# A change to a kernel

A Trainium2 kernel in raw Bass. Each change is traced through the code before it is run; then its result is given, and at the end why.

## The inputs

From the reference program:

~~~python
kernel_name = 'mk_flamingo_gated_d4_seqx_r8_a0c88b'
~~~

The reference program's inputs, by name, type and shape:

~~~text
x: float32 [8, 256, 128]
ctx_1024: float32 [8, 256, 128]
g_xattn: float32 [4]
g_ffn: float32 [4]
L0_xattn_random_features: float32 [8, 32]
L0_ffn_W_qkv: float32 [128, 384]
L0_ffn_b_qkv: float32 [384]
L0_ffn_W_gate: float32 [128, 8]
L0_ffn_b_gate: float32 [8]
L0_ffn_W_experts: float32 [8, 128, 128]
L0_ffn_b_experts: float32 [8, 128]
L1_xattn_Wq: float32 [128, 512]
L1_xattn_Wkv: float32 [128, 1024]
L1_xattn_Wout: float32 [512, 128]
L1_xattn_bout: float32 [128]
L1_ffn_w_router: float32 [128, 8]
L1_ffn_fc1_w: float32 [8, 128, 256]
L1_ffn_fc2_w: float32 [8, 128, 128]
L1_ffn_gate_w: float32 [128, 256]
L1_ffn_up_w: float32 [128, 256]
L1_ffn_down_w: float32 [256, 128]
L2_xattn_Wq: float32 [128, 128]
L2_xattn_bq: float32 [128]
L2_xattn_Wk: float32 [128, 128]
L2_xattn_bk: float32 [128]
L2_xattn_Wv: float32 [128, 128]
L2_xattn_bv: float32 [128]
L2_xattn_Wo: float32 [128, 128]
L2_xattn_bo: float32 [128]
L2_ffn_shared_w1: float32 [128, 512]
L2_ffn_shared_b1: float32 [512]
L2_ffn_shared_w2: float32 [512, 128]
L2_ffn_shared_b2: float32 [128]
L2_ffn_router_w: float32 [128, 8]
L2_ffn_router_b: float32 [8]
L2_ffn_exp_w1: float32 [8, 128, 512]
L2_ffn_exp_b1: float32 [8, 512]
L2_ffn_exp_w2: float32 [8, 512, 128]
L2_ffn_exp_b2: float32 [8, 128]
L3_xattn_Wq: float32 [128, 128]
L3_xattn_bq: float32 [128]
L3_xattn_Wk: float32 [128, 128]
L3_xattn_bk: float32 [128]
L3_xattn_Wv: float32 [128, 128]
L3_xattn_bv: float32 [128]
L3_xattn_Wo: float32 [128, 128]
L3_xattn_bo: float32 [128]
L3_ffn_sim_matrix: float32 [128, 16]
L3_ffn_gates: float32 [16]
L3_ffn_q_proj: float32 [16, 128, 128]
L3_ffn_k_proj: float32 [16, 128, 128]
L3_ffn_v_proj: float32 [16, 128, 128]
L3_ffn_o_proj: float32 [16, 128, 128]
~~~

## The kernel

This version passes the check below. Parts that the changes do not touch are left out, as marked.

~~~python
from contextlib import ExitStack
import numpy as np
import concourse.bass as bass
from concourse import mybir
F32, BF16 = mybir.dt.float32, mybir.dt.bfloat16
ACT = mybir.ActivationFunctionType
ALU = mybir.AluOpType
AX = mybir.AxisListType
NB, T, D = 8, 256, 128
P = 128
NT = T // P
H, HD = 16, 8
PAD = 32
HG = P // PAD
NG = H // HG
M_RF = 32
H1, HD1 = 8, 64
E8, E16 = 8, 16
PARTS = 3
# ... lines 20 to 26 stand in the diff
PACK3 = [("router1", E8), ("fc1", E8 * 2 * D), ("fc2", E8 * D), ("gate_w", 2 * D), ("up_w", 2 * D), ("down_w", 2 * D),
         ("wq2", D), ("wk2", D), ("wv2", 128), ("wo2", 128),
# ... lines 29 to 61 left out
    return sum(n for _, n in pack)
class Counter:
    def __init__(self, sem):
        self.sem, self.total = sem, 0
class Signal:
    def __init__(self, counter, steps):
        self.counter, self.base = counter, counter.total
        counter.total += steps
    def at(self, n):
        return self.counter.sem, self.base + n
    def one(self):
        return self.counter.sem, 1
    def landed(self):
        return self.counter.sem, 16
class Chain:
    def __init__(self, signal):
        self.done, self.n = signal, 0
# ... lines 79 to 87 left out
class Shared:
    def __init__(self, nc, ctx):
        self.nc, self.ctx = nc, ctx
        self.sems, self.bufs, self.w = {}, {}, {}
        self.block_ctx, self.first, self.last, self.lasting = ExitStack(), None, None, -1
        self.psum = [ctx.enter_context(nc.psum_tensor(f"bank{i}", [P, 512], F32)) for i in range(8)]
    def sb(self, name, shape, dtype=F32):
        if name not in self.bufs:
            self.bufs[name] = self.ctx.enter_context(self.nc.sbuf_tensor(name, shape, dtype))
        return self.bufs[name]
# ... lines 98 to 101 left out
        return self.nc.tensor.transpose(out, tile, self.w["ident"])
    def lasting_sem(self, name):
        sem = self.ctx.enter_context(self.nc.semaphore(name))
        self.lasting = max(self.lasting, sem.num)
        return sem
    def sem(self, name, steps):
        if name not in self.sems:
            sem = self.block_ctx.enter_context(self.nc.semaphore(name))
            self.first = sem.num if self.first is None else min(self.first, sem.num)
            self.last = sem.num if self.last is None else max(self.last, sem.num)
            self.sems[name] = Counter(sem)
        return Signal(self.sems[name], steps)
    def end_block(self):
        assert self.first > self.lasting
        self.nc.all_engine_barrier(sems_to_clear=range(self.first, self.last + 1))
        self.block_ctx.close()
        self.sems, self.first, self.last = {}, None, None
class Workspace:
    def __init__(self, k, side):
        self.whole = k.sb(f"work{side}", [P, 4 * NG, T])
        self.kT, self.qT, self.oT, self.extra = (self.whole[:, i * NG:(i + 1) * NG, :] for i in range(4))
        self.work = self.extra.rearrange("p (u j) t -> p u j t", j=NT)
# ... lines 124 to 139 stand in the diff
        self.o = self.oT.rearrange("p (j c) t -> p j (c t)", j=NT)
        self.work = k.sb("top_work", [P, 2, NT, T])
        self.p, self.pT = k.sb("top_p", [P, 2, NT, T])[:, :, :, :], k.sb("top_pT", [P, 2, NT, T])[:, :, :, :]
class Units:
    def units(self, first, count, rounds, tail, closing):
        self.first, self.count, self.rounds = first, count, rounds
# ... lines 146 to 149 left out
    def at(self, s, lag, r):
        u, rest = divmod(s - self.first - r, self.rounds)
        return u - lag if s >= self.first and rest == 0 and 0 <= u - lag < self.count else -1
# ... lines 153 to 157 left out
        self.ring = 1 if self.banks[0] is self.banks[1] else 2
        self.work, self.rest = buf.work, k.sb("top_rest", [P, NT, T])
# ... lines 160 to 238 left out
    def __init__(self, k, side, tag, x, bank):
        self.k, self.x, self.bank = k, x, bank
        self.y, self.yT = k.sb(f"y{side}", [P, NT, D]), k.sb(f"yT{side}", [P, T])
        self.stats, self.mv = k.sb(f"ln_stats{side}", [P, NT, 6]), k.sb(f"ln_mv{side}", [P, NT, 2])
        self.var, self.rstd = k.sb(f"ln_var{side}", [P, NT]), k.sb(f"ln_rstd{side}", [P, NT])
        n = f"ln{side}{tag}_"
        self.chain = Chain(k.sem(n + "dve", 4))
        self.var_ready, self.rstd_ready = k.sem(n + "var_ready", 1), k.sem(n + "rstd_ready", 1)
        self.y_ready, self.turned, self.yT_ready = k.sem(n + "y_ready", 2), k.sem(n + "turned", 2), k.sem(n + "yT_ready", 1)
# ... lines 248 to 257 left out
    def dve_scale(self, dve, before=None):
# ... lines 259 to 276 left out
    RING = 4
    def __init__(self, k, side, x, ctxT, ctx_tok, banks, load, start=None):
        self.name = "performer"
        self.k, self.x, self.ctxT, self.ctx_tok, self.banks, self.load, self.start = k, x, ctxT, ctx_tok, banks, load, start
# ... lines 281 to 283 left out
        self.qf, self.kf, self.q1 = work.qT, work.kT, work.extra
# ... lines 285 to 287 left out
        self.oT = work.oT
# ... lines 289 to 293 left out
        self.q1_ready = k.sem(n + "q1", 16)
        self.a_ps, self.a_copied, self.a_masked = k.sem(n + "a_ps", 16), k.sem(n + "a_copied", 16), k.sem(n + "a_masked", 8)
        self.pv_done, self.oT_copied, self.back = k.sem(n + "pv", 8), k.sem(n + "oT", 4), k.sem(n + "back", 8)
# ... lines 297 to 313 left out
                nc.tensor.matmul(out[g], w["hsum"][:, g * P:(g + 1) * P], self.ksq, start=False,
                                 stop=True).then_inc(*self.proj_ready.one())
# ... lines 316 to 409 left out
            nc.gpsimd.tensor_tensor(v, v, self.k.w["tri"].unsqueeze(1).unsqueeze(1).broadcast_to([P, 2, 2, P]),
                                    ALU.mult).then_inc(*self.a_masked.one())
# ... lines 412 to 444 left out
class HeadsStart(Units):
    def __init__(self, k, side, layer, x, ctxT, banks, tops, before):
        self.name = f"start{layer}"
        self.k, self.x, self.ctxT, self.banks, self.layer, self.tops, self.before = k, x, ctxT, banks, layer, tops, before
# ... lines 449 to 454 stand in the diff
    def pe(self, pe, s):
        nc, w, b, L = self.k.nc, self.k.w, self.banks, self.layer
        if s == 0:
            self.before.wait_banks(pe)
            nc.tensor.matmul(b[2][:, 0:T], w[f"wk{L}"], self.ctxT[:, :], start=True, stop=True).then_inc(*self.proj.one())
# ... lines 460 to 466 left out
        if s == 2:
            pe.wait_ge(*self.ln.yT_ready.at(1))
            nc.tensor.matmul(b[1][:, 0:T], w[f"wq{L}"], self.ln.yT[:, :], start=True, stop=True).then_inc(*self.proj.one())
    def act(self, act, s):
# ... lines 471 to 477 stand in the diff
        if s == 1:
# ... lines 479 to 485 stand in the diff
        if s == 0:
            v = self.tops.heads_v
            self.k.nc.gpsimd.memset(v[:, :, :, HD:HD + 1], 1.0).then_inc(*self.padded.one())
# ... lines 489 to 494 stand in the diff
        if s == 1:
            self.ln.dve_scale(dve)
class HeadsTop(TopSelect):
    def __init__(self, k, layer, banks, tops, topk, before, previous=None, start=None):
        self.name = f"heads{layer}"
        self.previous, self.start = previous, start
        self.k, self.banks, self.topk, self.tops, self.before = k, banks, topk, tops, before
        buf = TopSpace(k)
        self.v, self.p, self.oT = tops.heads_v, buf.p, buf.oT
        self.pT = [buf.pT[:, u, :, :] for u in range(2)] + tops.pT3
        self.nmax = k.sb("top_nmax", [P, H, NT])
# ... lines 506 to 524 stand in the diff
            for u in range(self.ring):
                self.score(pe, u)
        u = self.at(s, 0, 2) + self.ring
        if self.ring <= u < H:
# ... lines 529 to 543 left out
    def pe_pv(self, pe, u):
        g = u // HG
        pe.wait_ge(*self.pT_copied.at(u + HG))
        if g >= 2:
            pe.wait_ge(*self.oT_copied.at(g - 1))
        elif u == 0 and self.previous is not None:
            pe.wait_ge(*self.previous.o_ready.at(self.previous.count))
        for kt in range(NT):
            for i in range(HG):
                mm = self.k.nc.tensor.matmul(self.banks[3][PAD * i:PAD * (i + 1), (g % 2) * T:(g % 2 + 1) * T],
# ... lines 554 to 566 stand in the diff
        u = self.at(s, 2, 0)
        if u >= 0 and u % HG == HG - 1:
            g = u // HG
            act.wait_ge(*self.pv_done.at(g + 1))
            if g == 0 and self.before is not None:
                act.wait_ge(*self.before.back.at(NT))
            self.k.nc.scalar.activation(self.oT[:, g, :], self.banks[3][:, (g % 2) * T:(g % 2 + 1) * T],
# ... lines 574 to 599 stand in the diff
            if u >= 0:
                yield from self.select(dve, u, r)
class HeadsEnd(Units):
    def __init__(self, k, side, layer, x, bank, gate, tops=None, gated=None):
        self.name = f"end{layer}"
        self.tops, self.gated = tops, gated
        self.k, self.x, self.bank, self.layer, self.gate = k, x, bank, layer, gate
        self.oT = TopSpace(k).oT
        self.o, self.otT = k.sb(f"y{side}", [P, NT, D]), k.sb(f"yT{side}", [P, T])
        self.rden = k.sb("top_rden", [P, NT, H])
        n = "end_"
        self.chain = Chain(k.sem(n + "dve", 3))
        self.back, self.o_ready, self.o_turned = k.sem(n + "back", 2), k.sem(n + "o", 2), k.sem(n + "o_turned", 1)
        self.otT_ready, self.out_ps = k.sem(n + "otT", 1), k.sem(n + "out", 1)
        self.units(5, 0, 1, 0, 0)
    def cuts(self, s):
        return 1 if s < NT or s == 4 else 0
    def pe(self, pe, s):
        nc, w, b, L = self.k.nc, self.k.w, self.bank, self.layer
# ... lines 619 to 662 left out
class PlainHeads(Units):
    RING = 4
    def __init__(self, k, side, layer, x, ctxT, banks, tag, gate=None, router=None, before=None, start=None, gated=None):
        self.name = f"heads{layer}"
        self.gated = gated
        self.k, self.x, self.banks, self.layer, self.gate = k, x, banks, layer, gate
        self.before, self.start = before, start
        self.order = "kqv" if ctxT is None else "kvq"
        self.ln = LayerNorm(k, side, tag, x, banks[0])
# ... lines 672 to 678 stand in the diff
        self.rden, self.o = k.sb(f"att_rden{side}", [P, NT, H]), self.ln.y
        self.otT = self.ln.yT
        n = f"att{side}_"
        self.chain = Chain(k.sem(n + "dve", 2 if gate is None else 3))
        self.proj, self.proj_copied = k.sem(n + "proj", 3), k.sem(n + "proj_copied", 3)
        self.scores, self.max_ready, self.exp_done = k.sem(n + "scores", 16), k.sem(n + "max", 16), k.sem(n + "exp", 16)
# ... lines 685 to 691 stand in the diff
        if u == 0:
# ... lines 693 to 704 stand in the diff
        return early if s == 0 else self.order[len(early):] if s == 2 else ""
    def project(self, pe, what):
        nc, w, b, L = self.k.nc, self.k.w, self.banks, self.layer
        if what == "k":
# ... lines 709 to 722 left out
    def pe(self, pe, s):
        nc, w, b, L = self.k.nc, self.k.w, self.banks, self.layer
# ... lines 725 to 732 left out
        for what in self.projected(s):
# ... lines 734 to 801 left out
    def act(self, act, s):
        nc, b, L = self.k.nc, self.banks, self.layer
        if s == 1:
            self.ln.act(act)
        for what in self.projected(s):
            act.wait_ge(*self.proj.at(self.order.index(what) + 1))
            if what == "v":
# ... lines 809 to 822 stand in the diff
            if u >= 2:
                act.wait_ge(*self.pT_ps.at(u - 1))
            for j in range(NT):
                e = nc.scalar.activation(self.p[:, u % 2, j, :], b[u % 2][:, j * T:(j + 1) * T], ACT.Exp,
                                         bias=self.nmax[:, u, j:j + 1])
            e.then_inc(*self.exp_done.one())
        u = self.at(s, 2, 0)
        if u >= 0:
            act.wait_ge(*self.pT_ps.at(u + 1))
            if u >= 4:
                act.wait_ge(*self.pv_done.at(u // HG))
            nc.scalar.activation(self.pT[u % 4], b[2][:, :].rearrange("p (k t) -> p k t", k=NT), ACT.Copy).then_inc(*self.pT_copied.one())
        u = self.at(s, 3, 0)
        if u >= 0 and u % HG == HG - 1:
            g = u // HG
            act.wait_ge(*self.pv_done.at(g + 1))
            nc.scalar.activation(self.oT[:, g, :], b[3][:, (g % 2) * T:(g % 2 + 1) * T], ACT.Copy).then_inc(*self.oT_copied.one())
# ... lines 840 to 860 stand in the diff
            if self.gated is not None:
                dve.wait_ge(*self.gated.chain.done.at(1))
# ... lines 863 to 885 left out
    def __init__(self, k, side, x, ctxT, banks, tops, before, weights=None, wide=None):
        self.name = "start1"
        self.wide = wide
        self.k, self.x, self.ctxT, self.banks, self.tops, self.before, self.weights = k, x, ctxT, banks, tops, before, weights
        self.ln = LayerNorm(k, side, "d", x, banks[0])
        n = "start_"
        self.proj, self.proj_copied, self.padded = k.sem(n + "proj", 10), k.sem(n + "proj_copied", 6), k.sem(n + "padded", 1)
        self.units(3, 0, 1, 0, 0)
# ... lines 894 to 951 left out
    def __init__(self, k, banks, tops, before, previous=None, start=None):
        self.name = "wide"
        self.previous, self.start = previous, start
        self.k, self.banks, self.tops, self.before = k, banks, tops, before
        buf = TopSpace(k)
# ... lines 957 to 960 left out
        self.scores, self.max_ready, self.exp_done = k.sem(n + "scores", 8), k.sem(n + "max", 8), k.sem(n + "exp", 8)
        self.p_ready, self.pT_ps, self.pT_copied = k.sem(n + "p", 8), k.sem(n + "pT_ps", 8), k.sem(n + "pT", 8)
        self.pv_done, self.rden_ready, self.o_ready = k.sem(n + "pv", 8), k.sem(n + "rden", 8), k.sem(n + "o", 8)
# ... lines 964 to 1041 left out
    def __init__(self, k, side, x, banks, gate):
        self.name = "end1"
        self.k, self.x, self.banks, self.gate = k, x, banks, gate
        self.o = TopSpace(k).o
        self.otT = Workspace(k, side).kT.rearrange("p (j a) (b t) -> p j (a b) t", j=NT, t=P)
        n = "end_"
        self.chain = Chain(k.sem(n + "dve", 1))
        self.back, self.otT_ready, self.out_ps = k.sem(n + "back", 2), k.sem(n + "otT", 2), k.sem(n + "out", 1)
        self.units(3, 0, 1, 0, 0)
# ... lines 1051 to 1083 left out
    def __init__(self, k, side, x, bank, gate, rest, tops=None, mix=None):
        self.name = "end1"
        self.tops, self.mix = tops, mix
        self.k, self.x, self.bank, self.gate = k, x, bank, gate
        self.o, self.otT = TopSpace(k).o, rest.rearrange("p (j a) (b t) -> p j (a b) t", j=NT, t=P)
        n = "end_"
        self.chain = Chain(k.sem(n + "dve", 1))
        self.back, self.otT_ready, self.out_ps = k.sem(n + "back", 2), k.sem(n + "otT", 2), k.sem(n + "out", 1)
        self.units(4, 0, 1, 0, 0)
# ... lines 1093 to 1128 left out
    def __init__(self, k, side, tag, kind, lhsT, weight, bias, bank, t_bank=None):
        self.k, self.kind, self.lhsT, self.weight, self.bias, self.bank, self.t_bank = k, kind, lhsT, weight, bias, bank, t_bank
        self.nmax, self.sum = k.sb(f"rt_nmax{side}", [P, NT]), k.sb(f"rt_sum{side}", [P, NT])
# ... lines 1132 to 1142 left out
        self.comb_ready = k.sem(n + "comb", 1)
# ... lines 1144 to 1204 left out
        comb, chosen = self.comb[:, :, 0:E8], self.wk[:, :, 0:E8]
# ... lines 1206 to 1225 left out
    def __init__(self, k, side, x, out, att, banks, gate, stored=None):
        self.name = "linear"
        self.stored = stored
        self.k, self.x, self.out, self.att, self.banks, self.gate = k, x, out, att, banks, gate
        self.yT, self.rt = att.ln.yT, att.rt
# ... lines 1231 to 1235 left out
        self.parts = E8 // self.PART
# ... lines 1237 to 1240 left out
        j, part = divmod(u, self.parts)
# ... lines 1242 to 1306 left out
class WeightedSum:
    def __init__(self, k, side, tag, comb, acc, part):
        self.k, self.comb, self.acc, self.part = k, comb, acc, part
        n = f"sum{side}{tag}_"
        self.taken, self.added = k.sem(n + "taken", 9), k.sem(n + "added", 8)
    def act_first(self, y):
        self.k.nc.scalar.activation(self.acc[:, :, :], y, ACT.Copy).then_inc(*self.taken.one())
    def act_expert(self, act, e, y):
        if e >= 2:
            act.wait_ge(*self.added.at(e - 1))
        for j in range(NT):
            ins = self.k.nc.scalar.activation(self.part[:, e % 2, j, :], y[:, j * D:(j + 1) * D], ACT.Copy,
                                              scale=self.comb[:, j, e:e + 1])
# ... lines 1320 to 1326 left out
class GatedExperts(Units):
    def __init__(self, k, side, x, banks, gate):
        self.name = "gated"
        self.k, self.x, self.banks, self.gate = k, x, banks, gate
        self.ln = LayerNorm(k, side, "a", x, banks[0])
# ... lines 1332 to 1338 stand in the diff
        self.hT_ready, self.y_ps = k.sem(n + "hT", 10), k.sem(n + "y_ps", 9)
        self.N = 2 + E8
        self.units(3, self.N, 1, 3, 1)
    def wait_banks(self, pe):
        pe.wait_ge(*self.hT_ready.at(self.N))
        pe.wait_ge(*self.sum.taken.at(E8 + 1))
# ... lines 1345 to 1436 left out
        self.k, self.x, self.bank, self.gate = k, x, bank, gate
        self.ln = LayerNorm(k, side, "a", x, bank)
        self.rt = Router(k, side, "a", "top", self.ln.yT, "router1", None, bank)
        self.th, self.hT = rest[:, 0, :], rest[:, 1:3, :]
        self.sum = WeightedSum(k, side, "a", self.rt.comb, rest[:, 3, :].rearrange("p (j d) -> p j d", j=NT),
                               rest[:, 4:6, :].rearrange("p e (j d) -> p e j d", j=NT))
# ... lines 1443 to 1543 left out
class GeluExperts(Units):
    SLOTS = 3
    def __init__(self, k, side, tag, x, banks, gate, w2_slots, slots_free=None):
# ... lines 1547 to 1550 left out
        self.k, self.x, self.banks, self.gate = k, x, banks, gate
        self.ln = LayerNorm(k, side, tag, x, banks[0])
# ... lines 1553 to 1559 stand in the diff
        self.N = 1 + E8
        self.units(3, self.N, 2, 4, 1)
    def wait_banks(self, pe):
        pe.wait_ge(*self.hT_ready.at(self.N * FF2))
        pe.wait_ge(*self.sum.taken.at(E8 + 1))
# ... lines 1565 to 1648 left out
    def sync(self, sp):
# ... lines 1650 to 1652 left out
        for u in range(self.N):
# ... lines 1654 to 1658 left out
            sp.dma_start(self.w2_slots[u % self.SLOTS], self.k.experts_dram[:, (self.N + u) * n:(self.N + u + 1) * n]).then_inc(*self.w2_in[u % self.SLOTS].landed())
class MixedAttention(Units):
    SUM = 6
    def __init__(self, k, side, x, batch, bank, gate):
        self.name = "mixed"
        self.k, self.x, self.batch, self.bank, self.gate = k, x, batch, bank, gate
# ... lines 1665 to 1667 left out
        self.m8, self.none, self.ngm = k.sb("mix_m8", [P, NT, 8]), k.sb("mix_none", [P, NT]), k.sb("mix_ngm", [P, NT])
# ... lines 1669 to 1676 stand in the diff
        n = "mix_"
# ... lines 1678 to 1680 left out
        self.turned, self.wT_ready, self.parts_ready = k.sem(n + "turned", 1), k.sem(n + "wT", 1), k.sem(n + "parts", 4)
        self.wb_ps, self.wb_ready, self.z_ready = k.sem(n + "wb_ps", 8), k.sem(n + "wb", 8), k.sem(n + "z", 8)
        self.qkv_ps, self.qkv_copied = k.sem(n + "qkv_ps", 2), k.sem(n + "qkv", 3)
        self.scores, self.max_ready, self.exp_done, self.p_ready = k.sem(n + "scores", 1), k.sem(n + "max", 1), k.sem(n + "exp", 2), k.sem(n + "p", 2)
        self.pT_ps, self.pT_copied, self.o_ps, self.o_copied = k.sem(n + "pT_ps", 1), k.sem(n + "pT", 1), k.sem(n + "o_ps", 1), k.sem(n + "o", 1)
        self.zo2_ready, self.out_ps, self.x_done = k.sem(n + "zo2", 8), k.sem(n + "out", 1), k.sem(n + "x_done", 2)
# ... lines 1687 to 1918 left out
    def __init__(self, *args):
        super().__init__(*args)
        self.zp_ready, self.zo_ready = self.k.sem("mix_zp", 2), self.k.sem("mix_zo", 6)
        self.home = [*self.k.psum[0:7], self.bank]
        self.v_bank, self.s_bank, self.t_bank = self.k.psum[4:7]
        self.steps = 13
# ... lines 1925 to 2070 left out
    def __init__(self, k, i, tops, weights=None, load_here=False, rest=None, mix=None, loads=None, wide=None):
        self.k, self.batch, b = k, i, k.psum[0:4]
        self.load_here = load_here
        x, self.ctxT, self.load = k.x[i % 3], k.ctxT[i % 3], k.sem("load", 48) if load_here else loads and loads.load
        att = PlainHeads(k, "P", 0, k.x_in, None, b, "b", router=("prob", "gate0", "bgate0"))
        self.linear = LinearExperts(k, "P", k.x_in, x, att, b, 4, mix and mix.stored)
        self.start = WideStart(k, "P", x, self.ctxT, b, tops, self.linear, weights, wide)
        self.stages = [Performer(k, "P", k.x_in, self.ctxT, k.ctx_tok, b, self.load, rest and rest.start), att, self.linear, self.start]
# ... lines 2079 to 2082 left out
    def __init__(self, k, i, first=None, rest=None):
        self.k, self.batch, self.load, self.first, self.rest = k, i, k.sem("load", 48), first, rest
# ... lines 2085 to 2098 left out
    def __init__(self, k, i, tops=None, gated=None):
        self.end = HeadsEnd(k, "M", 3, k.x[i % 3], k.psum[7], 3, tops, gated)
        kind = MixedAttentionInManyBanks if i == NB - 1 else MixedAttention
        self.mix = kind(k, "M", k.x[i % 3], i, k.psum[7], 7)
        self.stages = [self.end, self.mix]
# ... lines 2104 to 2106 left out
    def __init__(self, k, dram, weights_in):
        self.k, self.dram, self.weights_in = k, dram, weights_in
# ... lines 2109 to 2114 left out
    def __init__(self, k, top_banks, tops, before, previous=None, start=None):
        self.top = WideTop(k, top_banks, tops, before, previous, start)
        self.stages = [self.top]
class Chunk2(Chunk):
    def __init__(self, k, i, tops):
        x, ctxT, b = k.x[i % 3], k.ctxT[i % 3], k.psum[0:4]
        self.end, gated = WideEnd(k, "P", x, b, 1), GatedExperts(k, "P", x, b, 5)
        self.gelu = GeluExperts(k, "P", "c", x, b, 6, tops.spare)
        self.stages = [self.end, gated, PlainHeads(k, "P", 2, x, ctxT, b, "b", gate=2, before=gated), self.gelu,
                       HeadsStart(k, "P", 3, x, ctxT, b, tops, self.gelu)]
# ... lines 2125 to 2127 left out
    def __init__(self, k, i, tops=None, mix=None):
        x, spare = k.x[i % 3], k.sb("mix_rest", [P, 8, T])
        self.end = WideEndInOneBank(k, "M", x, k.psum[7], 1, k.sb("mix_z", [P, E16, T])[:, 0:4, :], tops, mix)
        self.gated = GatedInOneBank(k, "M", x, k.psum[7], 5, spare)
        self.stages = [self.end, self.gated]
class RestOfChunk2(Chunk):
    def __init__(self, k, i, tops, start, slots_free, gated):
        x, ctxT, b = k.x[i % 3], k.ctxT[i % 3], k.psum[0:4]
        self.gelu = GeluExperts(k, "P", "a", x, b, 6, tops.spare, slots_free)
        self.start = HeadsStart(k, "P", 3, x, ctxT, b, tops, self.gelu)
        self.stages = [PlainHeads(k, "P", 2, x, ctxT, b, "b", gate=2, start=start, gated=gated), self.gelu, self.start]
# ... lines 2139 to 2141 left out
    def __init__(self, k, top_banks, tops, before, previous=None, start=None):
        self.top = HeadsTop(k, 3, top_banks, tops, 32, before, previous, start)
        self.stages = [self.top]
# ... lines 2145 to 2201 left out
def flamingo(nc, dram):
    with ExitStack() as ctx:
# ... lines 2204 to 2231 left out
        k.bq_scaled = {f"bq{L}": k.sb(f"bq{L}_scaled", [P, 1]) for L in (0, 2, 3)}
        all_ctx, sq = k.sb("mix_wb", [P, E16, T]), k.tops[0].whole
# ... lines 2234 to 2240 stand in the diff
            "simn_in", "simn", "load")}
        preset, chain = setup_sems["preset"], Chain(Signal(Counter(setup_sems["dve"]), 2))
        least_ready, least_row, least1_ready, least_bc = (setup_sems[n] for n in ("least", "least_row", "least1", "least_bc"))
        g_ps, gates_ps, gates_th, simsq_ready, sim_ps, simn_in, simn_ready = (
            setup_sems[n] for n in ("g_ps", "gates_ps", "gates_th", "simsq", "sim_ps", "simn_in", "simn"))
        lg, pr_both = k.sb("mix_lg", [P, NT, E16 + 6]), [k.sb(f"rt_pr{side}", [P, NT, E8 + 6]) for side in "PM"]
        combP, parts = k.sb("rt_combP", [P, NT, P]), k.sb("mix_parts", [P, NT, P], BF16)
        heads_v = k.sb("att_vP", [P, NT, H, PAD])
        with nc.Block() as block:
            @block.sync
            def _(sp):
                sp.dma_start(ctx16, dram["ctx"].rearrange("(p n) d -> p (n d)", p=P)).then_inc(all_ctx_in, 16)
                sp.dma_start(row[:, :], dram["rows"]).then_inc(rows_in, 16)
                for name, pack in FIRST:
                    sp.dma_start(k.bufs[name][:, :], dram[name]).then_inc(weights_in[name], 16)
                load_batch(k, sp, 0, Signal(Counter(setup_sems["load"]), 48))
                sp.wait_ge(setup_sems["load"], 3 * 16)
                for name, pack in FIRST:
# ... lines 2259 to 2264 stand in the diff
                    nc.gpsimd.memset(pr[:, :, E8:], SENT).then_inc(preset, 1)
                nc.gpsimd.memset(combP[:, :, E8:E8 + 1], 1.0).then_inc(preset, 1)
                nc.gpsimd.memset(combP[:, :, E8 + 1:], 0.0).then_inc(preset, 1)
# ... lines 2268 to 2274 stand in the diff
            def _(dve):
# ... lines 2276 to 2281 left out
                v.tensor_reduce(least1[:, :], k.psum[0][0:1, 0:P], AX.X, ALU.min).then_inc(least1_ready, 1)
                dve.wait_ge(least_bc, 1)
# ... lines 2284 to 2292 left out
                for L in (0, 2, 3):
                    v.tensor_scalar(k.bq_scaled[f"bq{L}"][:, :], k.w[f"bq{L}"], HD ** -0.5, None, ALU.mult)
            @block.tensor
            def _(pe):
                pe.wait_ge(weights_in["const"], 16)
# ... lines 2298 to 2309 stand in the diff
                nc.scalar.activation(k.ident16[:, :], k.w["ident"], ACT.Copy)
                nc.scalar.activation(k.part_rows16[:, :], k.w["part_rows"], ACT.Copy)
                act.wait_ge(g_ps, 1)
                nc.scalar.activation(k.tg[:, :], k.psum[2][:, 0:8], ACT.Tanh)
                act.wait_ge(gates_ps, 1)
                nc.scalar.activation(th[:, :], k.psum[3][:, 0:E16], ACT.Tanh, scale=0.5).then_inc(gates_th, 1)
# ... lines 2316 to 2324 left out
        wide, rest, mix, loads = None, None, None, None
        lanes, syncs = {"Q": [], "P": [], "M": []}, []
        for i in range(2, NB):
            first = FirstOfChunk2(k, i - 1, wide and wide.top, mix and mix.mix)
# ... lines 2329 to 2346 left out
def kernel(**inputs):
# ... lines 2348 to 2360 left out
    hsum = np.zeros((NG, HG, HD, NG, HG, PAD), f)
    for g in range(NG):
        for h in range(HG):
            rf[g, h, :, g, h, :] = a["L0_xattn_random_features"]
# ... lines 2365 to 2371 stand in the diff
        "part_rows": np.concatenate([np.tile(np.eye(E16, dtype=f), (PARTS, 1)), np.zeros((P - PARTS * E16, E16), f)]),
# ... lines 2373 to 2403 left out
    dram = {n[3:]: nc.dram_tensor(n, v.shape, F32, kind="ExternalInput").ap() for n, v in arrays.items()}
    dram["out"] = nc.dram_tensor("out_x", (NB * T, D), F32, kind="ExternalOutput").ap()
# ... lines 2406 to 2408 left out
~~~

## The check

Each version is built for the chip and then run in the instruction-level simulator with its race detector on. The run must end, and the outputs must be finite and agree with the reference within bounds. A version can fail by a data race, a semaphore race, a deadlock, NaN or inf, wrong values, a read of memory that it has not written, or a refusal by the build. The simulator fills memory that was never written with NaN and refuses most reads of bytes that still belong to an earlier tile.

## Change 1, to the kernel above

~~~diff
--- before.py
+++ after.py
@@ -20,7 +20,7 @@
 FF2 = 4
 SENT, GONE = -1.0e38, -3.0e38
 RF_SCALE = float(D) ** -0.25
-CONST = [("ident", 128), ("tri", 128), ("ones", 128), ("hsum", NG * 128), ("head_rows", H), ("group_rows", HG), ("group_eps", HG), ("part_rows", E16),
+CONST = [("ident", 128), ("tri", 128), ("hsum", NG * 128), ("head_rows", H), ("group_rows", HG), ("group_eps", HG), ("part_rows", E16),
          ("sim", E16), ("bq0", 1), ("bk0", 1), ("bq2", 1), ("bk2", 1), ("bq3", 1), ("bk3", 1)]
 PACK1 = [("rf", NG * 128), ("wq0", D), ("wk0", D), ("wv0", 128), ("gate0", E8), ("exp0", E8 * D), ("bias0", D)]
 PACK2 = [("wq1", H1 * HD1), ("wk1", H1 * HD1), ("wv1", H1 * HD1), ("wo1", 4 * D)]
@@ -124,16 +124,39 @@
         self.part = self.oT[:, 0:2, :].rearrange("p e (j d) -> p e j d", j=NT)
         self.v = k.sb(f"att_v{side}", [P, NT, H, PAD])
         self.p, self.pT = k.sb(f"att_p{side}", [P, 2, NT, T])[:, :, :, :], k.sb(f"att_pT{side}", [P, 2, NT, T])[:, :, :, :]
+LANDED = 2 * PARTS * 16
+def split(k, pool, source, parts, done, first):
+    k.nc.gpsimd.tensor_tensor(source, source, parts[:, 0, :], ALU.subtract).then_inc(*done.one())
+    pool.wait_ge(*done.at(first + 1))
+    k.nc.gpsimd.tensor_copy(parts[:, 1, :], source).then_inc(*done.one())
+    pool.wait_ge(*done.at(first + 2))
+    k.nc.gpsimd.tensor_tensor(parts[:, 2, :], source, parts[:, 1, :], ALU.subtract).then_inc(*done.one())
+class HeadStack:
+    def __init__(self, parts, ring, n):
+        self.k_parts, self.q_parts = (parts[:, i, :, :] for i in range(2))
+        self.ring, self.slots = n, ring
+    def keys(self, u):
+        return self.slots[0:PARTS * PARTS * HD, u % self.ring, 0, :]
+    def queries(self, u, j):
+        return self.slots[0:PARTS * PARTS * HD, u % self.ring, 1, j * P:(j + 1) * P]
+    def load(self, eng, u, stacked):
+        rows = slice(u * HD, (u + 1) * HD)
+        for a in range(PARTS):
+            at, slot = slice(a * PARTS * HD, (a + 1) * PARTS * HD), u % self.ring
+            eng.dma_start(self.slots[at, slot, 0, :], self.k_parts[rows, :, :]).then_inc(*stacked.landed())
+            eng.dma_start(self.slots[at, slot, 1, :], self.q_parts[rows, a:a + 1, :].broadcast_to([HD, PARTS, T])).then_inc(*stacked.landed())
 class TopSet:
     def __init__(self, k, lane):
-        self.whole = k.sb(f"top_qk{lane}", [P, 2 * NG, T])
+        self.whole = k.sb(f"top_qk{lane}", [P, 2 * NG + 1, T])
         self.kT, self.qT = self.whole[:, 0:NG, :], self.whole[:, NG:2 * NG, :]
         self.v = k.sb(f"top_v{lane}", [P, NT * H1 * (HD1 + 1)])
         self.wide_v = self.v.rearrange("p (j h c) -> p j h c", j=NT, h=H1)
         self.heads_v = self.v[:, 0:NT * H * PAD].rearrange("p (j h c) -> p j h c", j=NT, h=H)
-        self.k3, self.q3, self.q1 = self.kT[:, 0, :], self.kT[:, 1, :], self.qT[:, 2:4, :]
+        last = self.whole[:, 2 * NG - 2:2 * NG + 1, :].rearrange("p a t -> p (a t)").bitcast(BF16)
+        self.stack = HeadStack(last.rearrange("p (w i t) -> p w i t", w=2, i=PARTS),
+                               self.kT[:, 0:2, :].rearrange("p a t -> p (a t)").bitcast(BF16).rearrange("p (u w t) -> p u w t", u=2, w=2), 2)
         self.pT3 = [self.kT[:, 2:4, :], self.qT[:, 0:2, :]]
-        self.spare = [t.rearrange("p a t -> p (a t)") for t in self.pT3 + [self.q1]]
+        self.spare = [t.rearrange("p a t -> p (a t)") for t in self.pT3 + [self.qT[:, 2:4, :]]]
 class TopSpace:
     def __init__(self, k):
         self.oT = k.sb("top_o", [P, NG, T])
@@ -449,6 +472,9 @@
         self.ln = LayerNorm(k, side, "d", x, banks[0])
         n = "start_"
         self.proj, self.proj_copied, self.padded = k.sem(n + "proj", 3), k.sem(n + "proj_copied", 3), k.sem(n + "padded", 2)
+        p, stack = Workspace(k, side).p, tops.stack
+        self.k32, self.q32, self.k_parts, self.q_parts = p[:, 0, 0, :], p[:, 0, 1, :], stack.k_parts, stack.q_parts
+        self.leading, self.split = k.sem(n + "leading", 2), k.sem(n + "split", 2 * PARTS)
         self.units(3, 0, 1, 0, 0)
     def cuts(self, s):
         return LayerNorm.CUTS if s == 0 else 0
@@ -471,7 +497,8 @@
         nc, w, b, L = self.k.nc, self.k.w, self.banks, self.layer
         if s == 0:
             act.wait_ge(*self.proj.at(1))
-            nc.scalar.activation(self.tops.k3, b[2][:, 0:T], ACT.Identity, bias=w[f"bk{L}"]).then_inc(*self.proj_copied.one())
+            nc.scalar.activation(self.k32, b[2][:, 0:T], ACT.Identity, bias=w[f"bk{L}"]).then_inc(*self.leading.one())
+            nc.scalar.activation(self.k_parts[:, 0, :], b[2][:, 0:T], ACT.Identity, bias=w[f"bk{L}"]).then_inc(*self.proj_copied.one())
             act.wait_ge(*self.proj.at(2))
             nc.scalar.activation(self.tops.heads_v[:, :, :, 0:HD], b[3][:, 0:NT * D].rearrange("p (j h d) -> p j h d", j=NT, d=HD),
                                  ACT.Copy).then_inc(*self.proj_copied.one())
@@ -479,7 +506,9 @@
             self.ln.act(act)
         if s == 2:
             act.wait_ge(*self.proj.at(3))
-            nc.scalar.activation(self.tops.q3, b[1][:, 0:T], ACT.Identity, bias=self.k.bq_scaled[f"bq{L}"][:, :],
+            scaled = self.k.bq_scaled[f"bq{L}"][:, :]
+            nc.scalar.activation(self.q32, b[1][:, 0:T], ACT.Identity, bias=scaled, scale=HD ** -0.5).then_inc(*self.leading.one())
+            nc.scalar.activation(self.q_parts[:, 0, :], b[1][:, 0:T], ACT.Identity, bias=scaled,
                                  scale=HD ** -0.5).then_inc(*self.proj_copied.one())
             act.wait_ge(*self.proj_copied.at(3))
     def pool(self, pool, s):
@@ -489,6 +518,13 @@
             self.k.nc.gpsimd.memset(v[:, :, :, HD + 1:], 0.0).then_inc(*self.padded.one())
             self.ln.pool(pool)
             pool.wait_ge(*self.padded.at(2))
+            pool.wait_ge(*self.leading.at(1))
+            pool.wait_ge(*self.proj_copied.at(1))
+            split(self.k, pool, self.k32, self.k_parts, self.split, 0)
+        if s == 2:
+            pool.wait_ge(*self.leading.at(2))
+            pool.wait_ge(*self.proj_copied.at(3))
+            split(self.k, pool, self.q32, self.q_parts, self.split, PARTS)
     def dve(self, dve, s):
         if s == 0:
             yield from self.ln.dve_stats(dve)
@@ -506,19 +542,17 @@
         n = "top_"
         self.scores, self.max_ready, self.exp_done = k.sem(n + "scores", 16), k.sem(n + "max", 16), k.sem(n + "exp", 16)
         self.pT_ps, self.pT_copied, self.p_ready = k.sem(n + "pT_ps", 16), k.sem(n + "pT", 16), k.sem(n + "p", 16)
-        self.pv_done, self.oT_copied, self.q1_ready = k.sem(n + "pv", 4), k.sem(n + "oT", 4), k.sem(n + "q1", 16)
+        self.pv_done, self.oT_copied, self.stacked = k.sem(n + "pv", 4), k.sem(n + "oT", 4), k.sem(n + "stack", LANDED * H)
         self.top_buffers(k, buf, n, H, topk // 8)
         self.units(1, H, topk // 8, 5, 0)
     def score(self, pe, u):
-        pe.wait_ge(*self.q1_ready.at(u + 1))
-        if u == 0 and self.start is not None:
-            pe.wait_ge(*self.start.proj_copied.at(3))
+        pe.wait_ge(*self.stacked.at(LANDED * (u + 1)))
         self.score_banks_free(pe, u)
         if u >= self.ring:
             pe.wait_ge(*self.exp_done.at(u - self.ring + 1))
         for j in range(NT):
-            mm = self.k.nc.tensor.matmul(self.banks[u % 2][:, j * T:(j + 1) * T], self.tops.q1[:, u % 2, j * P:(j + 1) * P],
-                                         self.tops.k3, start=True, stop=True)
+            mm = self.k.nc.tensor.matmul(self.banks[u % 2][:, j * T:(j + 1) * T], self.tops.stack.queries(u, j),
+                                         self.tops.stack.keys(u), start=True, stop=True)
         mm.then_inc(*self.scores.one())
     def pe(self, pe, s):
         if s == 0:
@@ -554,13 +588,24 @@
                                              self.v[:, kt, u + i, :], self.pT[i][:, kt, :],
                                              start=(kt == 0), stop=(kt == NT - 1))
         mm.then_inc(*self.pv_done.one())
+    def stack(self, act, u):
+        if u >= 2:
+            act.wait_ge(*self.scores.at(u - 1))
+        self.tops.stack.load(act, u, self.stacked)
     def act(self, act, s):
+        if s == 0:
+            if self.start is not None:
+                act.wait_ge(*self.start.split.at(2 * PARTS))
+            for u in range(2):
+                self.stack(act, u)
         u = self.at(s, 1, 1)
         if u >= 0:
             self.exp_rest(act, u)
         u = self.at(s, 0, 1)
         if u >= 0:
             self.exp_scores(act, u)
+            if u + 2 < H:
+                self.stack(act, u + 2)
         u = self.at(s, 1, 3)
         if u >= 0:
             self.copy_pT(act, u)
@@ -574,26 +619,13 @@
                                         ACT.Copy).then_inc(*self.oT_copied.one())
             if g == NG - 1:
                 act.wait_ge(*self.oT_copied.at(NG))
-    def pool_q1(self, pool, u):
-        if u >= 2:
-            pool.wait_ge(*self.scores.at(u - 1))
-        self.k.nc.gpsimd.tensor_scalar(self.tops.q1[:, u % 2, :], self.tops.q3, self.k.w["head_rows"][:, u:u + 1], 1.0,
-                                       ALU.mult, ALU.mult).then_inc(*self.q1_ready.one())
     def pool(self, pool, s):
-        if s == 0:
-            if self.start is not None:
-                pool.wait_ge(*self.start.proj_copied.at(3))
-            for u in range(2):
-                self.pool_q1(pool, u)
         u = self.at(s, 0, 0)
         if u >= 0:
             self.negative_max(pool, u)
         u = self.at(s, 1, 2)
         if u >= 0:
             self.keep_top(pool, u)
-        u = self.at(s, 0, 0) + 2
-        if 2 <= u < H:
-            self.pool_q1(pool, u)
     def dve(self, dve, s):
         for r in range(self.rounds):
             u = self.at(s, 0, r)
@@ -672,7 +704,10 @@
         self.rt = None if router is None else Router(k, side, "a", router[0], self.ln.yT, *router[1:], banks[0], banks[3])
         self.kvT = self.ln.yT if ctxT is None else ctxT
         buf = Workspace(k, side)
-        self.kT, self.qT, self.q1 = buf.kT[:, 0, :], buf.kT[:, 1, :], buf.qT
+        self.stack = HeadStack(buf.kT.rearrange("p a t -> p (a t)").bitcast(BF16)[:, 0:2 * PARTS * T].rearrange(
+            "p (w i t) -> p w i t", w=2, i=PARTS), buf.qT.rearrange("p a t -> p (a t)").bitcast(BF16).rearrange(
+            "p (u w t) -> p u w t", u=self.RING, w=2), self.RING)
+        self.k32, self.q32 = buf.p[:, 0, 0, :], buf.p[:, 0, 1, :]
         self.v, self.p, self.oT = buf.v, buf.p, buf.oT
         self.pT = [t[:, u, :, :] for t in (buf.pT, buf.work) for u in range(2)]
         self.nmax = k.sb(f"att_tiny{side}", [P, NT, H]).rearrange("p j h -> p (j h)").rearrange("p (h j) -> p h j", j=NT)
@@ -685,7 +720,8 @@
         self.pT_ps, self.pT_copied = k.sem(n + "pT_ps", 16), k.sem(n + "pT", 16)
         self.pv_done, self.oT_copied, self.back = k.sem(n + "pv", 4), k.sem(n + "oT", 4), k.sem(n + "back", 1)
         self.o_ready, self.o_turned, self.otT_ready = k.sem(n + "o", 2), k.sem(n + "o_turned", 0 if gate is None else 1), k.sem(n + "otT", 0 if gate is None else 1)
-        self.out_ps, self.q1_ready = k.sem(n + "out", 0 if gate is None else 1), k.sem(n + "q1", 16)
+        self.out_ps, self.stacked = k.sem(n + "out", 0 if gate is None else 1), k.sem(n + "stack", LANDED * H)
+        self.leading, self.split = k.sem(n + "leading", 2), k.sem(n + "split", 2 * PARTS)
         closing = 0 if gate is None else 6
         self.units(4, H, 1, 3, closing)
     def score(self, pe, u):
@@ -693,12 +729,12 @@
             pe.wait_ge(*self.proj_copied.at(3))
             if self.rt is not None:
                 pe.wait_ge(*self.rt.e_ready.at(1))
-        pe.wait_ge(*self.q1_ready.at(u + 1))
+        pe.wait_ge(*self.stacked.at(LANDED * (u + 1)))
         if u >= 2:
             pe.wait_ge(*self.exp_done.at(u - 1))
         for j in range(NT):
-            mm = self.k.nc.tensor.matmul(self.banks[u % 2][:, j * T:(j + 1) * T], self.q1[:, u % self.RING, j * P:(j + 1) * P],
-                                         self.kT, start=True, stop=True)
+            mm = self.k.nc.tensor.matmul(self.banks[u % 2][:, j * T:(j + 1) * T], self.stack.queries(u, j),
+                                         self.stack.keys(u), start=True, stop=True)
         mm.then_inc(*self.scores.one())
     def projected(self, s):
         early = self.order[0:2] if self.order == "kvq" else ""
@@ -809,14 +845,25 @@
                 e = nc.scalar.activation(self.v[:, :, :, 0:HD], b[1][:, 0:NT * D].rearrange("p (j h d) -> p j h d", j=NT, d=HD),
                                          ACT.Copy)
             elif what == "k":
-                e = nc.scalar.activation(self.kT, b[2][:, 0:T], ACT.Identity, bias=self.k.w[f"bk{L}"])
+                bias = self.k.w[f"bk{L}"]
+                nc.scalar.activation(self.k32, b[2][:, 0:T], ACT.Identity, bias=bias).then_inc(*self.leading.one())
+                e = nc.scalar.activation(self.stack.k_parts[:, 0, :], b[2][:, 0:T], ACT.Identity, bias=bias)
             else:
-                e = nc.scalar.activation(self.qT, b[3][:, 0:T], ACT.Identity, bias=self.k.bq_scaled[f"bq{L}"][:, :], scale=HD ** -0.5)
+                bias = self.k.bq_scaled[f"bq{L}"][:, :]
+                nc.scalar.activation(self.q32, b[3][:, 0:T], ACT.Identity, bias=bias, scale=HD ** -0.5).then_inc(*self.leading.one())
+                e = nc.scalar.activation(self.stack.q_parts[:, 0, :], b[3][:, 0:T], ACT.Identity, bias=bias, scale=HD ** -0.5)
             e.then_inc(*self.proj_copied.one())
         if self.rt is not None and s == 3:
             self.rt.act_exp(act)
         if self.rt is not None and s == 5:
             self.rt.act_turn(act)
+        if s == 3:
+            act.wait_ge(*self.split.at(2 * PARTS))
+            for u in range(3):
+                self.load_stack(act, u)
+        u = self.at(s, 0, 0) + 3
+        if 3 <= u < H:
+            self.load_stack(act, u)
         u = self.at(s, 1, 0)
         if u >= 0:
             act.wait_ge(*self.max_ready.at(u + 1))
@@ -840,21 +887,19 @@
         if self.close(s) == 3:
             act.wait_ge(*self.o_turned.at(1))
             nc.scalar.activation(self.otT[:, :], b[2][:, 0:T], ACT.Copy).then_inc(*self.otT_ready.one())
-    def pool_q1(self, pool, u):
+    def load_stack(self, act, u):
         if u >= self.RING:
-            pool.wait_ge(*self.scores.at(u - self.RING + 1))
-        self.k.nc.gpsimd.tensor_scalar(self.q1[:, u % self.RING, :], self.qT, self.k.w["head_rows"][:, u:u + 1], 1.0,
-                                       ALU.mult, ALU.mult).then_inc(*self.q1_ready.one())
+            act.wait_ge(*self.scores.at(u - self.RING + 1))
+        self.stack.load(act, u, self.stacked)
     def pool(self, pool, s):
         if s == 0:
             self.ln.pool(pool)
-        if s == 2:
-            pool.wait_ge(*self.proj_copied.at(self.order.index("q") + 1))
-            for u in range(3):
-                self.pool_q1(pool, u)
-        u = self.at(s, 0, 0) + 3
-        if 3 <= u < H:
-            self.pool_q1(pool, u)
+        for what in self.projected(s):
+            if what != "v":
+                first, number = ("k", "q").index(what), self.order.index(what)
+                pool.wait_ge(*self.leading.at(first + 1))
+                pool.wait_ge(*self.proj_copied.at(number + 1))
+                split(self.k, pool, (self.k32, self.q32)[first], (self.stack.k_parts, self.stack.q_parts)[first], self.split, PARTS * first)
     def dve(self, dve, s):
         nc = self.k.nc
         if s == 0:
@@ -1332,7 +1377,7 @@
         self.rt = Router(k, side, "a", "top", self.ln.yT, "router1", None, banks[2])
         buf = Workspace(k, side)
         self.th, self.hT = buf.p[:, 0, :, :], buf.p[:, 1, :, :]
-        self.sum = WeightedSum(k, side, "a", self.rt.comb, k.sb(f"moe_acc{side}", [P, NT, D]), buf.part)
+        self.sum = WeightedSum(k, side, "a", self.rt.comb, buf.extra[:, 0, :].rearrange("p (j d) -> p j d", j=NT), buf.part)
         n = f"moe{side}_"
         self.chain = Chain(k.sem(n + "dve", 1))
         self.h_ps, self.th_ready, self.u_ready = k.sem(n + "h_ps", 10), k.sem(n + "th", 10), k.sem(n + "u", 10)
@@ -1553,7 +1598,7 @@
         self.rt = Router(k, side, tag, "renorm", self.ln.yT, "router2", "br2", banks[2], banks[3])
         buf = Workspace(k, side)
         self.hT = [buf.kT, buf.qT]
-        self.sum = WeightedSum(k, side, tag, self.rt.comb, k.sb(f"moe_acc{side}", [P, NT, D]), buf.part)
+        self.sum = WeightedSum(k, side, tag, self.rt.comb, buf.extra[:, 0, :].rearrange("p (j d) -> p j d", j=NT), buf.part)
         n = f"gelu{side}_"
         self.chain = Chain(k.sem(n + "dve", 1))
         self.h_ps, self.hT_ready, self.y_ps = k.sem(n + "h_ps", 18), k.sem(n + "hT", 36), k.sem(n + "y_ps", 9)
@@ -1669,8 +1714,9 @@
         self.gt, self.act_mask, self.wt = k.sb("mix_gt", [P, NT, E16]), k.sb("mix_mask", [P, NT, E16]), k.sb("mix_wt", [P, NT, E16])
         self.sum = k.sb("mix_sum", [P, NT])
         self.parts, self.left = k.sb("mix_parts", [P, NT, P], BF16), k.sb("mix_left", [P, NT, E16])
-        self.wT, self.wb, self.zT = k.sb("mix_wT", [P, T], BF16), k.sb("mix_wb", [P, E16, T]), k.sb("mix_z", [P, E16, T])
+        self.wb, self.zT = k.sb("mix_wb", [P, E16, T]), k.sb("mix_z", [P, E16, T])
         rest = k.sb("mix_rest", [P, 8, T])
+        self.wT = rest[:, 5, :].bitcast(BF16)[:, 0:T]
         self.qT, self.kT, self.oT, self.p, self.pT = rest[:, 0, :], rest[:, 1, :], rest[:, 2, :], rest[:, 4:6, :], rest[:, 6:8, :]
         self.v, self.sq = (rest[:, i, :].rearrange("p (j d) -> p j d", j=NT) for i in (3, 4))
         self.nmax, self.den, self.rden = k.sb("mix_nmax", [P, NT]), k.sb("mix_den", [P, NT]), k.sb("mix_rden", [P, NT])
@@ -2234,7 +2280,7 @@
         ctx16, sq16 = all_ctx[:, 0:8, :].rearrange("p a b -> p (a b)"), sq[:, 0:8, :].rearrange("p a b -> p (a b)")
         head_sq, least = Workspace(k, "P").p[:, 0, 0, :], k.sb("setup_least", [P, 1])
         least1, simsq, simn = k.sb("setup_least1", [1, 1]), *(k.sb("mix_gt", [P, NT, E16])[:, i, :] for i in range(2))
-        th = k.sb("mix_wt", [P, NT, E16])[:, 0, :]
+        th, ones = k.sb("mix_wt", [P, NT, E16])[:, 0, :], k.sb("top_p", [P, 2, NT, T])[:, 0, 0, 0:P]
         setup = ctx.enter_context(ExitStack())
         setup_sems = {n: setup.enter_context(nc.semaphore(f"setup_{n}")) for n in (
             "preset", "dve", "least", "least_row", "least1", "least_bc", "g_ps", "gates_ps", "gates_th", "simsq", "sim_ps",
@@ -2259,6 +2305,7 @@
                     sp.wait_ge(weights_in[name], 16)
             @block.gpsimd
             def _(pool):
+                nc.gpsimd.memset(ones, 1.0).then_inc(preset, 1)
                 nc.gpsimd.memset(k.half[:, :], -0.5).then_inc(preset, 1)
                 nc.gpsimd.memset(lg[:, :, E16:], SENT).then_inc(preset, 1)
                 for pr in pr_both:
@@ -2268,7 +2315,7 @@
                 nc.gpsimd.memset(parts[:, :, PARTS * E16:], 0.0).then_inc(preset, 1)
                 nc.gpsimd.memset(heads_v[:, :, :, HD:HD + 1], 1.0).then_inc(preset, 1)
                 nc.gpsimd.memset(heads_v[:, :, :, HD + 1:], 0.0).then_inc(preset, 1)
-                pool.wait_ge(preset, 1)
+                pool.wait_ge(preset, 2)
                 pool.wait_ge(simn_in, 1)
                 nc.gpsimd.tensor_tensor(simn[:, :], simsq[:, :], k.half[:, :], ALU.pow).then_inc(simn_ready, 1)
             @block.vector
@@ -2298,12 +2345,13 @@
                 pe.wait_ge(least_ready, 1)
                 k.turn(k.psum[0][0:1, 0:P], least[:, :]).then_inc(least_row, 1)
                 pe.wait_ge(least1_ready, 1)
-                nc.tensor.matmul(k.psum[1][:, 0:1], k.w["ones"][0:1, :], least1[:, :], start=True, stop=True).then_inc(least_bc, 1)
+                pe.wait_ge(preset, 1)
+                nc.tensor.matmul(k.psum[1][:, 0:1], ones[0:1, :], least1[:, :], start=True, stop=True).then_inc(least_bc, 1)
                 pe.wait_ge(rows_in, 16)
-                nc.tensor.matmul(k.psum[2][:, 0:8], k.w["ones"][0:1, :], k.w["g"], start=True, stop=True).then_inc(g_ps, 1)
-                nc.tensor.matmul(k.psum[3][:, 0:E16], k.w["ones"][0:1, :], k.w["gates"], start=True, stop=True).then_inc(gates_ps, 1)
+                nc.tensor.matmul(k.psum[2][:, 0:8], ones[0:1, :], k.w["g"], start=True, stop=True).then_inc(g_ps, 1)
+                nc.tensor.matmul(k.psum[3][:, 0:E16], ones[0:1, :], k.w["gates"], start=True, stop=True).then_inc(gates_ps, 1)
                 pe.wait_ge(simsq_ready, 1)
-                nc.tensor.matmul(k.psum[4][:, 0:E16], k.w["ones"], simsq[:, :], start=True, stop=True).then_inc(sim_ps, 1)
+                nc.tensor.matmul(k.psum[4][:, 0:E16], ones, simsq[:, :], start=True, stop=True).then_inc(sim_ps, 1)
             @block.scalar
             def _(act):
                 act.wait_ge(weights_in["const"], 16)
@@ -2365,7 +2413,7 @@
             hsum[g, h, :, g, h, :] = -0.5 * RF_SCALE
     w_qkv, b_qkv = a["L0_ffn_W_qkv"], a["L0_ffn_b_qkv"]
     parts = {
-        "ident": np.eye(P, dtype=f), "tri": np.triu(np.ones((P, P), f)), "ones": np.ones((P, P), f),
+        "ident": np.eye(P, dtype=f), "tri": np.triu(np.ones((P, P), f)),
         "hsum": hsum.reshape(D, -1), "head_rows": np.kron(np.eye(H, dtype=f), np.ones((HD, 1), f)),
         "group_rows": np.kron(np.eye(HG, dtype=f), np.ones((PAD, 1), f)),
         "group_eps": np.kron(np.eye(HG, dtype=f), np.full((PAD, 1), 1e-4, f)),
~~~

### Trace

1. Hunks in order.
- `CONST` loses `ones` (128 columns).
- New `LANDED = 2 * PARTS * 16 = 96`, `split`, `HeadStack`.
- `TopSet.whole` grows from 8 to 9 rows of T; `k3`, `q3`, `q1` go, `stack` comes.
- `HeadsStart` gets `k32`, `q32`, `leading` (2), `split` (6), two extra activations and Pool splits at s 0 and s 2.
- `HeadsTop` trades `q1_ready` for `stacked` (96*16 = 1536); Activation-queue DMAs load the stack; Pool loses `pool_q1`.
- `PlainHeads` gets the same change with ring 4.
- Both expert stages move `acc` to `buf.extra[:, 0, :]`.
- `MixedAttention.wT` moves into `rest[:, 5, :]`.
- Setup builds `ones` in `top_p` by memset, and the `preset` waits shift.
- `parts` drops `ones`.

2. Shapes of the stack. In `TopSet`, `whole[:, 6:9, :]` is 768 fp32, so 1536 bf16 = 2*3*256, which fits `w=2, i=PARTS`. `kT[:, 0:2, :]` is 512 fp32 = 1024 bf16 = 2*2*256. In `PlainHeads`, `kT` gives 2048 bf16, cut to `2 * PARTS * T` = 1536, and `qT` gives 2048 = 4*2*256. All fit.

3. Layout for head u. Rows are u*8 to u*8+7. For a = 0, 1, 2 the destination is partitions 24a to 24a+23. Keys send `[8, 3, 256]` and queries send part a broadcast to `[8, 3, 256]`. Partition 24a+3h+i then holds k part i and q part a of channel h. The matmul over 72 partitions sums all nine products. Source dim 0 is the partition dim and dim 1 steps inside the row, so the DMA does not step partitions in a later dim. The two sides have equal element counts, though the dims differ (24x256 against 8x3x256). No printed line shows whether the builder takes this, so no finding is drawn from it.

4. `split`. The first op does source -= part 0 and signals first+1. `pool.wait_ge(*done.at(first + 1))` precedes the bf16 copy, and `at(first + 2)` precedes the last subtract. Each Pool read of `source` and of `parts[:, 1, :]` therefore has a wait. Part 0 and the fp32 copy come from ScalarE, covered by `leading.at(...)` and `proj_copied.at(...)`. In `PlainHeads` k comes before q in both orders, "kvq" and "kqv", so first = 0 then 3 matches the order of increments.

5. Could `k32` be clobbered before it is split? It is `p[:, 0, 0, :]`, and exp of u=0 writes it. In `PlainHeads.act`, `act.wait_ge(*self.split.at(2 * PARTS))` at s == 3 comes before that exp on the same queue. That closes it.

6. Do the new `k_parts` writes land on GELU weight slots still in use? `spare[2]` is `whole[:, 6:8, :]`, and the k parts occupy its first 1536 bytes. `HeadsStart` writes them after `proj.at(1)`, whose matmul follows `self.before.wait_banks(pe)`. That waits for `sum.taken.at(E8 + 1)`, so every y product has been made and read out. The weight slots are no longer read.

7. Ring reuse. In `HeadsTop`, `stack(act, u)` for u=2 waits `scores.at(1)`, the score that read slot 0. For u=15 it waits `scores.at(14)`, head 13 in slot 1, correct. In `PlainHeads`, u=4 waits `scores.at(1)` and u=15 waits `scores.at(12)`, head 11 in slot 3. Reuse of a slot is guarded.

8. Do the readers know their data has landed? `score` has `pe.wait_ge(*self.stacked.at(LANDED * (u + 1)))`. For u=0 that is base + 96. In `HeadsTop.act` at s == 0, `for u in range(2): self.stack(act, u)` issues heads 0 and 1 back to back. `stack` waits only `if u >= 2`, and `load` contains no wait. So 12 DMAs, worth 192 increments, are in flight on the single semaphore `stacked`. The wait for 96 is meant for the six DMAs of head 0.

9. Can head 1's increments meet it? The Trainium skill's page "DMA: Bandwidth & Descriptors" says completion is not FIFO per issuing engine, and that two DMAs in flight sharing one semaphore can let the wait pass before the earlier one has fully landed. Example: five DMAs of head 0 landed (80), the sixth at 15 of 16, and one early increment from head 1 gives 96. The matmul then starts with rows missing. Sharing the Activation queue does not close this.

10. Is there any intermediate wait that would drain head 0 before head 1 is issued? Activation's printed lines have none between them. In `PlainHeads` it is wider: `for u in range(3): self.load_stack(act, u)` puts 18 DMAs (288 increments) in flight before the wait for 96. Later, in a middle trip of `HeadsTop`, head u+2 may be issued while u+1 is in flight, since its guard only concerns the score of u. The wait of head u+1 at 96*(u+2) can be met partly by head u+2.

11. Comparison with the other slot loads: the GELU stage uses `self.w2_in[u % self.SLOTS].landed()`, one semaphore per slot, and setup waits for the whole of `3 * 16`. The new ring does neither. The suspicion stands as a semaphore race, and the data read follows from it.

12. Setup. `ones` is the first memset and gives `preset` 1; `half` is second, and Pool waits 2 before `pow`. PE waits 1 before the first use of `ones[0:1, :]`. Pool is the only incrementer printed, so these counts are consistent. `ones` in `top_p` spans 128 columns, and the printed readers are all in the setup block.

13. The `acc` move: `extra[:, 0, :]` holds 256 fp32 = 2*128, and `part` lies in `oT[:, 0:2, :]`, disjoint. `wT` takes 256 bf16 inside `rest[:, 5, :]`, which `p` uses later; the lines that order them are left out. The space total cannot be formed; growth is about 1 KiB per top set, offset by the removed buffers.

14. Deadlock: Activation in `PlainHeads` waits at s == 3 for six splits, while Pool's q split is at s 2 or earlier and needs only earlier Activation copies. No cycle appears.

15. Weighing. The only fault found is the shared count on `stacked`, present on every build with two or three head loads in flight. A race detector that follows completion order should stop at the first score's wait in `PlainHeads` or `HeadsTop`. A data race on the slot is the same defect seen from the memory side, but the wait is met first. The forecast is a semaphore race.

Verdict before the run: it fails with a semaphore race (chance of passing: 12 in 100).

### Result

The version failed with a semaphore race.

~~~text
SemaphoreRace: PE (I-314) waits for semaphore $149 attP_stack >= 96, which can be met by Activation (I-657) (incremented it to 16), Activation (I-658) (incremented it to 32), Activation (I-659) (incremented it to 48), Activation (I-660) (incremented it to 64), Activation (I-661) (incremented it to 80), Activation (I-662) (incremented it to 96) and also by Activation (I-661) (incremented it to 80), Activation (I-662) (incremented it to 96), Activation (I-663) (incremented it to 112), Activation (I-664) (incremented it to 128), Activation (I-665) (incremented it to 144), Activation (I-666) (incremented it to 160): on hardware the wait may pass after either.
~~~

## Trying a fix

Steps 8 to 10 found it: I-657 to I-662 are head 0's six loads, and I-663 to I-666 belong to head 1. Each ring slot needs its own count, in `HeadsTop` too. `HeadsStart` also leaves Pool's last split uncollected before a block end; one wait covers that.

~~~diff
--- before.py
+++ after.py
@@ -526,4 +526,5 @@
             pool.wait_ge(*self.proj_copied.at(3))
             split(self.k, pool, self.q32, self.q_parts, self.split, PARTS)
+            pool.wait_ge(*self.split.at(2 * PARTS))
     def dve(self, dve, s):
         if s == 0:
@@ -543,9 +544,10 @@
         self.scores, self.max_ready, self.exp_done = k.sem(n + "scores", 16), k.sem(n + "max", 16), k.sem(n + "exp", 16)
         self.pT_ps, self.pT_copied, self.p_ready = k.sem(n + "pT_ps", 16), k.sem(n + "pT", 16), k.sem(n + "p", 16)
-        self.pv_done, self.oT_copied, self.stacked = k.sem(n + "pv", 4), k.sem(n + "oT", 4), k.sem(n + "stack", LANDED * H)
+        self.pv_done, self.oT_copied = k.sem(n + "pv", 4), k.sem(n + "oT", 4)
+        self.stacked = [k.sem(n + f"stack{i}", LANDED * H // 2) for i in range(2)]
         self.top_buffers(k, buf, n, H, topk // 8)
         self.units(1, H, topk // 8, 5, 0)
     def score(self, pe, u):
-        pe.wait_ge(*self.stacked.at(LANDED * (u + 1)))
+        pe.wait_ge(*self.stacked[u % 2].at(LANDED * (u // 2 + 1)))
         self.score_banks_free(pe, u)
         if u >= self.ring:
@@ -592,5 +594,5 @@
         if u >= 2:
             act.wait_ge(*self.scores.at(u - 1))
-        self.tops.stack.load(act, u, self.stacked)
+        self.tops.stack.load(act, u, self.stacked[u % 2])
     def act(self, act, s):
         if s == 0:
@@ -721,5 +723,6 @@
         self.pv_done, self.oT_copied, self.back = k.sem(n + "pv", 4), k.sem(n + "oT", 4), k.sem(n + "back", 1)
         self.o_ready, self.o_turned, self.otT_ready = k.sem(n + "o", 2), k.sem(n + "o_turned", 0 if gate is None else 1), k.sem(n + "otT", 0 if gate is None else 1)
-        self.out_ps, self.stacked = k.sem(n + "out", 0 if gate is None else 1), k.sem(n + "stack", LANDED * H)
+        self.out_ps = k.sem(n + "out", 0 if gate is None else 1)
+        self.stacked = [k.sem(n + f"stack{i}", LANDED * H // self.RING) for i in range(self.RING)]
         self.leading, self.split = k.sem(n + "leading", 2), k.sem(n + "split", 2 * PARTS)
         closing = 0 if gate is None else 6
@@ -730,5 +733,5 @@
             if self.rt is not None:
                 pe.wait_ge(*self.rt.e_ready.at(1))
-        pe.wait_ge(*self.stacked.at(LANDED * (u + 1)))
+        pe.wait_ge(*self.stacked[u % self.RING].at(LANDED * (u // self.RING + 1)))
         if u >= 2:
             pe.wait_ge(*self.exp_done.at(u - 1))
@@ -891,5 +894,5 @@
         if u >= self.RING:
             act.wait_ge(*self.scores.at(u - self.RING + 1))
-        self.stack.load(act, u, self.stacked)
+        self.stack.load(act, u, self.stacked[u % self.RING])
     def pool(self, pool, s):
         if s == 0:
~~~

Within one stage, a slot's next six loads are issued only after Activation has waited for `scores` of the head that last used the slot, and that score follows PE's wait. So no later increment of that stage can meet it. The patch adds three semaphores for `PlainHeads` and one for `HeadsTop`; the limit on semaphores could bind, though the message names only number 149. Left-out readers of the reused buffers, such as `wT` and the GELU slots, could still hide a second fault. Chance of passing: 77 in 100.

The patched version passed the check.

The pass confirms that one count per slot removes the reported race; the patched version was not run on a chip. All loads go through the two re-indexed calls, so the patch cures the fault and keeps the overlap of different slots' loads. The added wait for `split` rests on a guess at left-out lines: where `start` is given, `HeadsTop.act` already collects that count. Its need is not proven.

## Why change 1 failed

The deciding rule is the message's, and the page "DMA: Bandwidth & Descriptors" of the Trainium skill supports it: a count below the whole sum of the DMAs in flight does not show which of them have landed. Before the change `q1` was written by Pool compute instructions, one increment each and in order, so `u + 1` did name the heads that were ready. A chip could be harmed, since the matmul may read rows that have not landed (not run).

The trace in hindsight. The forecast was right, by the real cause; steps 8 to 10 decided it and hold. Step 15 left open which stage comes first; the message names `attP_stack`.

The patched version keeps the DMA shapes of step 3, so the check accepts them. Its pass also settles the `ones`, `acc` and `wT` moves, for the simulator only. Step 13 rested on left-out lines for `wT` and the space total. The trace named no second fault, and the runs showed none.

To carry over. When compute-written slots become DMA-filled slots, count the DMAs that can be in flight on each semaphore before each wait. If a later head's loads on the same semaphore can be issued before the earlier head's full count was awaited, an intermediate threshold does not show that the earlier head's loads have landed.
